# A change to a kernel

A Trainium2 kernel in Tile for eight cores. Each change is traced through the code before it is run; then its result is given, and at the end why.

## The reference

~~~python
import numpy as np
import jax
import jax.numpy as jnp
def _softmax(x, axis=-1):
    return jax.nn.softmax(x, axis=axis)
def _gelu(x):
    return jax.nn.gelu(x, approximate=True)
def _silu(x):
    return jax.nn.silu(x)
def _sigmoid(x):
    return jax.nn.sigmoid(x)
def _layernorm(x, axis=-1, eps=1e-05):
    m = jnp.mean(x, axis=axis, keepdims=True)
    v = jnp.var(x, axis=axis, keepdims=True)
    return (x - m) / jnp.sqrt(v + eps)
def _scatter_add(tgt, idx, src, axis=0):
    return tgt.at[idx].add(src)
def _segment_sum(src, seg, n):
    return jax.ops.segment_sum(src, seg, n)
kernel_name = 'mk_flamingo_gated_d1_seqx_r4_69a3da'
def setup_float32(seed: int=0):
    np.random.seed(seed)
    _w = jnp.asarray
    def _rec_inputs():
        import jax
        import jax.numpy as jnp
        _rk = jax.random.key(0)
        x = -0.000125 + 0.9999 * jax.random.normal(jax.random.fold_in(_rk, 1), (8, 256, 1024), jnp.float32)
        _lenS = 256 - jax.random.randint(jax.random.fold_in(_rk, 7), (8,), 0, max(1, 256 // 4) + 1, jnp.int32)
        _lenS2 = 256 - jax.random.randint(jax.random.fold_in(_rk, 8), (8,), 0, max(1, 256 // 4) + 1, jnp.int32)
        _ctx_4096P = jax.random.normal(jax.random.fold_in(_rk, 11), (8, 16, 1024), jnp.float32)
        _ctx_4096c = jax.random.dirichlet(jax.random.fold_in(_rk, 511), 0.3 * jnp.ones((16,), jnp.float32), (8, 256))
        _ctx_4096t = jnp.einsum('bsk,bkd->bsd', _ctx_4096c, _ctx_4096P)
        _ctx_4096t = _ctx_4096t * jax.lax.rsqrt(jnp.mean(jnp.square(_ctx_4096t)) + 1e-12) * 0.953939
        ctx_4096 = -1.52775e-05 + 0.999936 * (_ctx_4096t + 0.3 * jax.random.normal(jax.random.fold_in(_rk, 611), (8, 256, 1024), jnp.float32))
        _g = jax.random.normal(jax.random.fold_in(_rk, 9001), (2, 1), jnp.float32)
        _g = jnp.sign(_g) * jnp.maximum(jnp.abs(_g), 1.0) + (_g == 0) * 1.0
        g_xattn = _g[0]
        g_ffn = _g[1]
        return (x, ctx_4096, g_xattn, g_ffn)
    x, ctx_4096, g_xattn, g_ffn = _rec_inputs()
    def _L0_xattn_setup():
        import jax, jax.numpy as jnp
        import numpy as np
        B, C, D = (8, 256, 1024)
        GROUPS = 8
        ATTN_SCALE = 1.0
        RESID = 1.0
        EPS = 1e-05
        key = jax.random.key(0)
        ks = jax.random.split(key, 9)
        s = 1.0 / np.sqrt(C)
        return {'inp_q': jax.random.normal(ks[0], (B, C, D), jnp.float32), 'inp_k': jax.random.normal(ks[1], (B, C, D), jnp.float32), 'inp_v': jax.random.normal(ks[2], (B, C, D), jnp.float32), 'Wt': jax.random.normal(ks[3], (C, C), jnp.float32) * s, 'Wp': jax.random.normal(ks[4], (C, C), jnp.float32) * s, 'Wg': jax.random.normal(ks[5], (C, C), jnp.float32) * s, 'Wz': jax.random.normal(ks[6], (C, C // GROUPS), jnp.float32) * s, 'gn_w': jax.random.normal(ks[7], (C,), jnp.float32), 'gn_b': jax.random.normal(ks[8], (C,), jnp.float32)}
    _L0_xattn_all = _L0_xattn_setup()
    _L0_xattn_in = {k: v for k, v in _L0_xattn_all.items() if k in ('Wt', 'Wp', 'Wg', 'Wz', 'gn_w', 'gn_b')}
    del _L0_xattn_all
    def _L0_ffn_setup():
        import jax, jax.numpy as jnp
        import numpy as np
        IN_F = 1024
        OUT_F = 1024
        RANK = 8
        NUM_EXPERTS = 64
        TOP_K = 16
        ROUTER_DIM = 16
        ALPHA = 32
        SCALING = ALPHA / TOP_K
        BOTTLENECK = NUM_EXPERTS * RANK
        key = jax.random.key(0)
        ks = jax.random.split(key, 5)
        x = jax.random.normal(ks[0], (4, 1024, IN_F), dtype=jnp.float32)
        bound_a = float(np.sqrt(6.0 / IN_F))
        A_w = jax.random.uniform(ks[1], (BOTTLENECK, IN_F), jnp.float32, -bound_a, bound_a)
        B_w = jax.random.normal(ks[2], (OUT_F, BOTTLENECK), dtype=jnp.float32) * 0.02
        Wq_w = jax.random.normal(ks[3], (ROUTER_DIM, IN_F), dtype=jnp.float32) * 0.02
        keys = jax.random.normal(ks[4], (NUM_EXPERTS, ROUTER_DIM), dtype=jnp.float32) * 0.01
        return {'x': x, 'A_w': A_w, 'B_w': B_w, 'Wq_w': Wq_w, 'keys': keys}
    _L0_ffn_all = _L0_ffn_setup()
    _L0_ffn_in = {k: v for k, v in _L0_ffn_all.items() if k in ('A_w', 'B_w', 'Wq_w', 'keys')}
    del _L0_ffn_all
    return {'x': x, 'ctx_4096': ctx_4096, 'g_xattn': g_xattn, 'g_ffn': g_ffn, 'L0_xattn_Wt': _L0_xattn_in['Wt'], 'L0_xattn_Wp': _L0_xattn_in['Wp'], 'L0_xattn_Wg': _L0_xattn_in['Wg'], 'L0_xattn_Wz': _L0_xattn_in['Wz'], 'L0_xattn_gn_w': _L0_xattn_in['gn_w'], 'L0_xattn_gn_b': _L0_xattn_in['gn_b'], 'L0_ffn_A_w': _L0_ffn_in['A_w'], 'L0_ffn_B_w': _L0_ffn_in['B_w'], 'L0_ffn_Wq_w': _L0_ffn_in['Wq_w'], 'L0_ffn_keys': _L0_ffn_in['keys']}
def reference_float32(x, ctx_4096, g_xattn, g_ffn, L0_xattn_Wt, L0_xattn_Wp, L0_xattn_Wg, L0_xattn_Wz, L0_xattn_gn_w, L0_xattn_gn_b, L0_ffn_A_w, L0_ffn_B_w, L0_ffn_Wq_w, L0_ffn_keys):
    import jax
    import jax.numpy as jnp
    def _L0_xattn_ref(inp_q, inp_k, inp_v, Wt, Wp, Wg, Wz, gn_w, gn_b):
        import jax, jax.numpy as jnp
        import numpy as np
        B, C, D = (8, 256, 1024)
        GROUPS = 8
        ATTN_SCALE = 1.0
        RESID = 1.0
        EPS = 1e-05
        residual = inp_v * RESID
        t = jnp.einsum('oc,bcd->bod', Wt, inp_v)
        p = jnp.einsum('oc,bcd->bod', Wp, inp_q)
        g = jnp.einsum('oc,bcd->bod', Wg, inp_k)
        b, c, d = t.shape
        cg = c // GROUPS
        tg = t.reshape(b, GROUPS, cg * d)
        pg = p.reshape(b, GROUPS, cg * d)
        gg = g.reshape(b, GROUPS, cg * d)
        att = jnp.sum(pg * gg, axis=-1, keepdims=True) * ATTN_SCALE
        x = (att * tg).reshape(b, c, d)
        xg = x.reshape(b, GROUPS, cg, d)
        Wzg = Wz.reshape(GROUPS, cg, cg)
        y = jnp.einsum('goi,bgid->bgod', Wzg, xg).reshape(b, c, d)
        yg = y.reshape(b, GROUPS, cg * d)
        mu = jnp.mean(yg, axis=-1, keepdims=True)
        var = jnp.var(yg, axis=-1, keepdims=True)
        yn = ((yg - mu) * jax.lax.rsqrt(var + EPS)).reshape(b, c, d)
        return yn * gn_w[None, :, None] + gn_b[None, :, None] + residual
    def _L0_ffn_ref(x, A_w, B_w, Wq_w, keys):
        import jax, jax.numpy as jnp
        import numpy as np
        IN_F = 1024
        OUT_F = 1024
        RANK = 8
        NUM_EXPERTS = 64
        TOP_K = 16
        ROUTER_DIM = 16
        ALPHA = 32
        SCALING = ALPHA / TOP_K
        BOTTLENECK = NUM_EXPERTS * RANK
        q = jnp.einsum('bsd,rd->bsr', x, Wq_w)
        scores = jnp.einsum('bsr,er->bse', q, keys)
        top_vals, top_idx = jax.lax.top_k(scores, TOP_K)
        top_w = jax.nn.softmax(top_vals, axis=-1)
        gate = jnp.sum(jax.nn.one_hot(top_idx, NUM_EXPERTS, dtype=top_w.dtype) * top_w[..., None], axis=-2)
        z = jnp.einsum('bsd,nd->bsn', x, A_w)
        z = z.reshape(*z.shape[:-1], NUM_EXPERTS, RANK)
        z_gated = (z * gate[..., None]).reshape(*z.shape[:-2], BOTTLENECK)
        out = jnp.einsum('bsn,on->bso', z_gated, B_w) * SCALING
        return out
    x = x + jnp.tanh(g_xattn[0]) * _L0_xattn_ref(_layernorm(x, axis=-1), ctx_4096, ctx_4096, L0_xattn_Wt, L0_xattn_Wp, L0_xattn_Wg, L0_xattn_Wz, L0_xattn_gn_w, L0_xattn_gn_b)
    x = x + jnp.tanh(g_ffn[0]) * _L0_ffn_ref(_layernorm(x, axis=-1), L0_ffn_A_w, L0_ffn_B_w, L0_ffn_Wq_w, L0_ffn_keys)
    return x
_drawn_inputs = setup_float32
def setup_float32(seed=0):
    import zlib
    import numpy as np
    out = dict(_drawn_inputs(seed))
    spreads = {}
    factors = {}
    for name, (base, spread) in spreads.items():
        noise = np.random.default_rng([zlib.crc32(name.encode()), seed]).standard_normal(out[name].shape)
        drawn = base * np.exp(spread * noise) if base else spread * noise
        out[name] = jnp.asarray(drawn.astype(out[name].dtype))
    for name, factor in factors.items():
        out[name] = (out[name] * factor).astype(out[name].dtype)
    return out
def setup_inputs():
    return {k: jnp.asarray(v).astype(jnp.bfloat16) for k, v in setup_float32(0).items()}
def reference(**inputs):
    out = reference_float32(**{k: v.astype(jnp.float32) for k, v in inputs.items()})
    return jax.tree.map(lambda v: v.astype(jnp.bfloat16), out)
~~~

## The kernel

This version passes the check below.

~~~python
import concourse.bass as bass
from concourse import mybir
from concourse.libnrt import PhysicalAddress, get_dma_mask_from_physical, logical_to_physical_core_id
FP32 = mybir.dt.float32
BF16 = mybir.dt.bfloat16
ACT = mybir.ActivationFunctionType
ALU = mybir.AluOpType
ET = mybir.EngineType
P = 128
C, D, N, E, R = 256, 1024, 512, 64, 8
H = 512
AX = ("core_a", "core_b", "hbm")
ORDER = """
fill.4 cTp00 cTp01 cT00e cTp10 cT01e cTp11 cT10e xTp00 cT11e tgop xTp01 wzbg xT00e tgc01 S bn00 xT01e wzt M00
bn01 wzte tgc11 xTp10 xTp11 Sse xT10e wc ag0 bn11 wpp xve0 wce wgp bn10 M10 rx0 xT11e M01 SSg wgTe ag1 xve1
M11 tgc00 mh0 rx1 wpTe summ gates2 u00 gates hmg suma ml0 mh1 u01 sumb usq00 ml1 sumd T1h0 hc00 usq01 kt sumc
T1l0 kte tgc10 aS at0 gu0 qk aSe gvb0 ga0 u10 gwum gvc0 qke umg0 tfop saa0 bc2 u11 rch sac0 hc10 usq10 rs0
sab0 bS usq11 T1h1 sb0 bma0 T1l1 hc01 bSe su00 gu1 at1 gvb1 su01 ga1 x100 gvc1 rwb0 sab1 fill.1 xq000 saa1
var00 x101 res00 xq001 sac1 hc11 xq00e0 rs1 xq011 xq00e1 xq010 var01 xq01e1 umg1 xq01e0 sp00 sb1 bma1 bc3 tfg
sp01 vs0 su10 z000 mx0 r20 mr0 z010 sm0 my0 rt0 x110 ex0 z001 su11 ms0 ge0 xq10 rc0 z011 f0 xq10e zg00 var10
x111 sp10 zq00 zg01 xq11 zq00e var11 zq01 o0000 zq01e o0010 rwb1 xq11e o0011 vs1 o0001 y001 sp11 r21 o010 y000
mx1 mr1 o011 g0 rt1 my1 sm1 ms1 z100 y01 ex1 z101 ge1 z110 g1 rc1 f1 z111 zg10 zg11 zq10 zq10e zq11 o100 zq11e
o101 o110 y10 o111 g2 y11 g3
""".split()
ON_ACT = set("""
aSe cT00e cT01e cT10e mh0 mh1 qke su00 su01 su10 su11 wce wgTe xT00e xT01e xT10e xT11e xq00e0 xq10e xq11e
zq00e
""".split())
ON_POOL = set("""
gvc1 hc01 rt0 sac1 sb0 sb1 sumc sumd tfg tgc01 tgc10 tgc11 umg1 vs1 xve0
""".split())
def input_shard_spec():
    return {
        "x": (AX, None, None),
        "ctx_4096": (AX, None, None),
        "L0_ffn_A_w": (AX, None),
        "L0_ffn_B_w": (AX, None),
    }
def kernel(tc, ins, outs):
    nc = tc.nc
    out = outs[0]
    x_d = ins["x"][0]
    c_d = ins["ctx_4096"][0]
    v, s, g, te = nc.vector, nc.scalar, nc.gpsimd, nc.tensor
    HS = [slice(0, H), slice(H, D)]
    with tc.sbuf_pool(name="cst", bufs=1) as cp, tc.psum_pool(name="pa", bufs=7) as pa, tc.psum_pool(
        name="pw", bufs=1
    ) as pw:
        def ps(name, dt=FP32):
            return pa.tile([P, 512 if dt == FP32 else 1024], dt, name=name, tag="a")
        def sb(name, shape, dt=FP32):
            return cp.tile(shape, dt, name=name)
        def flat(t):
            return t.rearrange("p a b -> p (a b)")
        x_s = sb("x_s", [P, 2, D], BF16)
        c_s = sb("c_s", [P, 2, D], BF16)
        wt_n = sb("wt_n", [P, 2, C], BF16)
        wz_n = sb("wz_n", [P, 2, 32], BF16)
        wp_n = sb("wp_n", [P, 2, C], BF16)
        wg_n = sb("wg_n", [P, 2, C + 2], BF16)
        a_n = sb("a_n", [64, D], BF16)
        b_n = sb("b_n", [P, N], BF16)
        gnwb = sb("gnwb", [P, 2, 2], BF16)
        gts = sb("gts", [P, 2], BF16)
        keys_n = sb("keys_n", [E, 16], BF16)
        a_m = sb("a_m", [P, 576], BF16)
        a_r = sb("a_r", [P, 8, 576], BF16)
        wq_n = sb("wq_n", [16, P], BF16)
        b_m = sb("b_m", [P, 4, P], BF16)
        b_r = sb("b_r", [P, 8, 4, P], BF16)
        recv = sb("recv", [P, 8, 2, D], BF16)
        wu = sb("wu", [P, H], BF16)
        ident = sb("ident", [P, P], BF16)
        identf = sb("identf", [P, P])
        grp = sb("grp", [P, P])
        dum = sb("dum", [P, 2])
        mhalf = sb("mhalf", [P, 2])
        xT = sb("xT", [P, 8, C], BF16)
        cT = sb("cT", [P, 8, C + 2], BF16)
        with tc.collective(replica_groups=[list(range(8))], shared_outs=[a_r[:], b_r[:], recv[:]], sems=18) as cc, tc.manual_schedule():
            dma = nc.sync.dma_start
            def load(dst, nm):
                w = ins["L0_xattn_" + nm][:].rearrange("(t p) c -> p t c", p=P)
                dma(out=dst[:, :, 0 : w.shape[2]], in_=w)
            def rows_(dst, src, t, cols=slice(0, D)):
                dma(out=dst[:, t, cols], in_=src[t * P : (t + 1) * P, cols])
            for t in range(2):
                for h in range(2):
                    rows_(c_s, c_d, t, HS[h])
            rows_(x_s, x_d, 0, HS[0])
            rows_(x_s, x_d, 0, HS[1])
            load(wz_n, "Wz")
            load(wt_n, "Wt")
            rows_(x_s, x_d, 1, HS[0])
            rows_(x_s, x_d, 1, HS[1])
            load(wp_n, "Wp")
            load(wg_n, "Wg")
            dma(out=a_n[:], in_=ins["L0_ffn_A_w"][:])
            dma(out=b_n[:], in_=ins["L0_ffn_B_w"][:])
            with nc.allow_non_contiguous_dma(reason="tiny"):
                dma(out=keys_n[:], in_=ins["L0_ffn_keys"][:])
                dma(out=gnwb[:, 0, :], in_=ins["L0_xattn_gn_w"][:].rearrange("(t p) -> p t", p=P))
                dma(out=gnwb[:, 1, :], in_=ins["L0_xattn_gn_b"][:].rearrange("(t p) -> p t", p=P))
                dma(out=gts[:, 1:2], in_=ins["g_ffn"][:].partition_broadcast(P))
            v.memset(wu[:], 0.0)
            v.memset(dum[:], 0.0)
            s.activation(out=dum[:], in_=dum[:], func=ACT.Exp)
            g.memset(identf[:], 0.0)
            g.affine_select(out=identf[:], in_=identf[:], compare_op=ALU.not_equal, fill=1.0, base=0,
                            pattern=[[-1, P]], channel_multiplier=1)
            g.tensor_copy(out=ident[:], in_=identf[:])
            with nc.allow_non_contiguous_dma(reason="tiny"):
                g.dma_start(out=gts[:, 0:1], in_=ins["g_xattn"][:].partition_broadcast(P))
                pid = g.partition_id()
                g.dma_start(out=wq_n[:], in_=ins["L0_ffn_Wq_w"][:, bass.ds(pid * P, P)])
            v.memset(mhalf[:], -0.5)
            v.memset(grp[:], 0.0)
            for i in range(4):
                v.memset(grp[32 * i : 32 * i + 32, 32 * i : 32 * i + 32], 1.0 / 32.0)
            v.memset(cT[:, :, C : C + 2], 0.25)
            tiles = {}
            ops = {}
            def op(f):
                ops[f.__name__] = f
                return f
            def ev(name, dst, src):
                (s.copy if name in ON_ACT else v.tensor_copy)(out=dst, in_=src)
            def rpow(dst, src):
                g.tensor_tensor(out=dst, in0=src, in1=mhalf[:, 0 : dst.shape[1]], op=ALU.pow)
            def new(name, dt=FP32):
                tiles[name] = ps(name, dt)
                return tiles[name]
            def transp(name, n, src, rows=P, width=P):
                pt = new(name, BF16)
                for j in range(n):
                    te.transpose(pt[:, j * width : j * width + width], src(j), ident[0:width, 0:width])
                return pt
            def oct(pt):
                return pt[:].rearrange("p (a b) -> p a b", a=8)
            warm_t = pw.tile([P, H], FP32, name="warm_t", tag="w")
            def fill(n):
                for i in range(n):
                    te.matmul(warm_t[:], lhsT=wu[:, 0:P], rhs=wu[:], start=True, stop=True)
            def small(name, shape, dt=FP32):
                if name not in tiles:
                    tiles[name] = sb(name, shape, dt)
                return tiles[name]
            x1 = sb("x1", [P, 2, D], BF16)
            wzb = sb("wzb", [P, 2, P], BF16)
            wzT = sb("wzT", [P, 2, P], BF16)
            wcT_ = sb("wcT_", [P, 2, C], BF16)
            wpT_ = sb("wpT_", [P, 2, C], BF16)
            keysT = sb("keysT", [16, E], BF16)
            @op
            def wzbg():
                e = g if "wzbg" in ON_POOL else v
                for ot in range(2):
                    e.tensor_tensor(out=wzb[:, ot, :].rearrange("p (a b) -> p a b", a=4),
                                    in0=grp[:].rearrange("p (a b) -> p a b", a=4),
                                    in1=wz_n[:, ot, :].unsqueeze(1).to_broadcast([P, 4, 32]), op=ALU.mult)
            @op
            def wzt():
                transp("wzt", 2, lambda j: wzb[:, j, :])
            @op
            def wzte():
                s.activation(out=flat(wzT[:]), in_=tiles["wzt"][:, 0:256], func=ACT.Copy, scale=32.0)
            @op
            def wc():
                pt = new("wc")
                for ct in range(2):
                    for ot in range(2):
                        te.matmul(pt[:, ct * C + ot * P : ct * C + ot * P + P],
                                  lhsT=wt_n[:, ot, ct * P : ct * P + P], rhs=wzT[:, ot, :], start=True, stop=True)
            @op
            def wce():
                ev("wce", flat(wcT_[:]), tiles["wc"][:])
            @op
            def wpp():
                transp("wpp", 4, lambda j: wp_n[:, j % 2, (j // 2) * P : (j // 2) * P + P])
            @op
            def wpTe():
                ev("wpTe", flat(wpT_[:]), tiles["wpp"][:, 0:512])
            @op
            def aS():
                pt = new("aS", BF16)
                for j in range(8):
                    te.transpose(pt[:, j * 64 : j * 64 + 64], a_n[:, j * P : j * P + P], ident[0:64, 0:64])
            @op
            def aSe():
                ev("aSe", a_m[:, 0:512], tiles["aS"][:, 0:512])
            @op
            def kt():
                pt = new("kt", BF16)
                te.transpose(pt[0:16, 0:E], keys_n[:], ident[0:E, 0:E])
            @op
            def kte():
                src = tiles["kt"][0:16, 0:E]
                if "kte" in ON_ACT:
                    s.activation(out=keysT[:], in_=src, func=ACT.Copy, scale=32.0)
                else:
                    v.tensor_scalar(out=keysT[:], in0=src, scalar1=32.0, scalar2=None, op0=ALU.mult)
            @op
            def qk():
                pt = new("qk")
                te.matmul(pt[:, 0:E], lhsT=wq_n[:], rhs=keysT[:], start=True, stop=True)
            @op
            def qke():
                ev("qke", a_m[:, 512:576], tiles["qk"][:, 0:E])
            @op
            def bc2():
                cc.remote_dma_broadcast_einops(a_r[:], a_m[:], remote_sem=cc.sems[-2], repeat="R p f -> S p R f")
                cc.wait_inc(cc.sems[-2], 16, acquire=[a_r[:]])
            @op
            def bS():
                transp("bS", 4, lambda j: b_n[:, j * P : j * P + P])
            @op
            def bSe():
                ev("bSe", flat(b_m[:]), tiles["bS"][:, 0:512])
            @op
            def bc3():
                cc.remote_dma_broadcast_einops(b_r[:].rearrange("p r a b -> p r (a b)"), flat(b_m[:]),
                                               remote_sem=cc.sems[-1], repeat="R p f -> S p R f")
                cc.wait_inc(cc.sems[-1], 16, acquire=[b_r[:]])
            def wcT(ct, t):
                return wcT_[:, ct, t * P : t * P + P]
            def wpT(ct, t):
                return wpT_[:, ct, t * P : t * P + P]
            wgT = sb("wgT", [P, 2, C], BF16)
            @op
            def wgp():
                transp("wgp", 4, lambda j: wg_n[:, j % 2, (j // 2) * P : (j // 2) * P + P])
            @op
            def wgTe():
                ev("wgTe", flat(wgT[:]), tiles["wgp"][:, 0:512])
            tg = sb("tg", [P, 2])
            tf = sb("tf", [P, 1])
            xbn = sb("xbn", [P, 2, 12])
            xmv = sb("xmv", [P, 2, 2])
            xve = sb("xve", [P, 2])
            rx = sb("rx", [P, 2])
            SS = sb("SS", [P, 2, 2], BF16)
            Ss = sb("Ss", [P, 2])
            hm = sb("hm", [P, 2])
            hn = sb("hn", [P, 2])
            @op
            def tgop():
                s.activation(out=tg[:, 0:1], in_=gts[:, 0:1], func=ACT.Tanh)
            @op
            def tfop():
                s.activation(out=tg[:, 1:2], in_=gts[:, 1:2], func=ACT.Tanh)
            @op
            def tfg():
                e = g if "tfg" in ON_POOL else v
                e.tensor_scalar(out=tf[:], in0=tg[:, 1:2], scalar1=64.0, scalar2=None, op0=ALU.mult)
            @op
            def S():
                pt = new("S")
                for t in range(2):
                    for dt in range(8):
                        te.matmul(pt[:, t : t + 1], lhsT=cT[:, dt, t * P : t * P + P], rhs=cT[:, dt, C : C + 1],
                                  start=(dt == 0), stop=(dt == 7))
            @op
            def Sse():
                v.tensor_copy(out=Ss[:], in_=tiles["S"][:, 0:2])
            @op
            def SSg():
                g.tensor_copy(out=SS[:, :, 0], in_=Ss[:])
                g.tensor_tensor(out=SS[:, :, 1], in0=Ss[:], in1=SS[:, :, 0], op=ALU.subtract)
            @op
            def hmg():
                g.tensor_scalar(out=hm[:], in0=Ss[:], scalar1=tg[:, 0:1], scalar2=4.0 / D, op0=ALU.mult, op1=ALU.mult)
                g.tensor_tensor(out=hm[:], in0=hm[:], in1=xmv[:, :, 0], op=ALU.add)
                g.tensor_scalar(out=hn[:], in0=hm[:], scalar1=-1.0, scalar2=None, op0=ALU.mult)
            mh = sb("mh", [P, 2, C + 2], BF16)
            ml = sb("ml", [P, 2, C + 2], BF16)
            hc = sb("hc", [P, 2, D], BF16)
            ujk = sb("ujk", [P, H], BF16)
            ust = sb("ust", [P, 2, 4])
            nb = sb("nb", [P, 2])
            Gs = sb("Gs", [P, 4, 2])
            G1 = sb("G1", [P, 4])
            Gn = sb("Gn", [P, 2])
            @op
            def summ():
                pt = new("G")
                for k in range(2):
                    for t in range(2):
                        for ct in range(2):
                            te.matmul(pt[:, 4 * k + 2 * t : 4 * k + 2 * t + 2],
                                      lhsT=wcT(ct, t) if k else wgT[:, ct, t * P : t * P + P],
                                      rhs=SS[:, ct, :], start=(ct == 0), stop=(ct == 1))
            @op
            def suma():
                v.tensor_copy(out=flat(Gs[:]), in_=tiles["G"][:, 0:8])
            @op
            def sumb():
                e = g if "sumb" in ON_POOL else v
                e.tensor_tensor(out=G1[:], in0=Gs[:, :, 0], in1=Gs[:, :, 1], op=ALU.add)
            @op
            def sumc():
                e = g if "sumc" in ON_POOL else v
                for col, k in ((0, 4.0 / D), (1, 2.0 / D)):
                    e.tensor_scalar(out=ust[:, :, col], in0=G1[:, 2:4], scalar1=k, scalar2=None, op0=ALU.mult)
            @op
            def sumd():
                e = g if "sumd" in ON_POOL else v
                e.tensor_scalar(out=Gn[:], in0=G1[:, 0:2], scalar1=-1.0 / 64.0, scalar2=None, op0=ALU.mult)
                e.tensor_copy(out=wg_n[:, :, C], in_=Gn[:])
                e.tensor_tensor(out=wg_n[:, :, C + 1], in0=Gn[:], in1=wg_n[:, :, C], op=ALU.subtract)
            at = sb("at", [P, 2])
            junk = sb("junk", [P, C + 2], BF16)
            gwh = sb("gwh", [P, 2, 2])
            rc0 = sb("rc0", [P, 2])
            gwu = sb("gwu", [P, 2])
            sc = sb("sc", [P, 2])
            ck = sb("ck", [P, 2])
            @op
            def gates():
                e = g if "gates" in ON_POOL else v
                e.tensor_scalar(out=gwh[:, :, 0], in0=gnwb[:, 0, :], scalar1=tg[:, 0:1], scalar2=0.5, op0=ALU.mult,
                                op1=ALU.mult)
            @op
            def gates2():
                e = g if "gates2" in ON_POOL else v
                e.tensor_scalar(out=rc0[:], in0=gnwb[:, 1, :], scalar1=tg[:, 0:1], scalar2=None, op0=ALU.mult)
            @op
            def rch():
                g.tensor_tensor(out=rc0[:], in0=rc0[:], in1=hm[:], op=ALU.add)
            @op
            def gwum():
                g.tensor_scalar(out=gwu[:], in0=ust[:, :, 0], scalar1=-1.0, scalar2=None, op0=ALU.mult)
                g.tensor_tensor(out=gwh[:, :, 1], in0=gwu[:], in1=gwh[:, :, 0], op=ALU.mult)
            sq = sb("sq", [P, D], BF16)
            var = sb("var", [P, 2, 2])
            vsum = sb("vsum", [P, 2])
            r2 = sb("r2", [P, 2])
            def per_tile(t):
                tsl = slice(t * P, t * P + P)
                T = str(t)
                x1T = sb("x1T" + T, [P, 8, P], BF16)
                zg = sb("zg" + T, [P, N], BF16)
                zT = sb("zT" + T, [P, 4, P], BF16)
                y = sb("y" + T, [P, D], BF16)
                tiles["y" + T] = y
                gus = sb("gus" + T, [P, 3])
                gjk = sb("gjk" + T, [P, 2])
                gvr = sb("gvr" + T, [P, 1])
                rt = sb("rt" + T, [P, 1])
                av = sb("av" + T, [P, 1])
                aw = sb("aw" + T, [P, 2])
                umg = sb("umg" + T, [P, 1])
                rs = sb("rs" + T, [P, 1])
                m8 = sb("m8" + T, [P, 16])
                s1 = sb("s1" + T, [P, E])
                s2 = sb("s2" + T, [P, E])
                ex = sb("ex" + T, [P, E])
                sm = sb("sm" + T, [P, E])
                nm = sb("nm" + T, [P, 1])
                ge = sb("ge" + T, [P, E])
                ss = sb("ss" + T, [P, 1])
                f = sb("f" + T, [P, 1])
                def o(name):
                    def deco(fn):
                        ops[name] = fn
                        return fn
                    return deco
                def half_ops(h):
                    k = T + str(h)
                    d4 = slice(4 * h, 4 * h + 4)
                    def quad(pt):
                        return pt[:, 0:H].rearrange("p (a b) -> p a b", a=4)
                    @o("xTp" + k)
                    def _():
                        transp("xTp" + k, 4, lambda j: x_s[:, t, (4 * h + j) * P : (4 * h + j) * P + P])
                    @o("cTp" + k)
                    def _():
                        transp("cTp" + k, 4, lambda j: c_s[:, t, (4 * h + j) * P : (4 * h + j) * P + P])
                    @o("xT" + k + "e")
                    def _():
                        ev("xT" + k + "e", xT[:, d4, tsl], quad(tiles["xTp" + k]))
                    @o("cT" + k + "e")
                    def _():
                        ev("cT" + k + "e", cT[:, d4, tsl], quad(tiles["cTp" + k]))
                    @o("M" + k)
                    def _():
                        pt = new("M" + T) if h == 0 else tiles["M" + T]
                        for dt in range(4 * h, 4 * h + 4):
                            te.matmul(pt[:, 0 : C + 2], lhsT=xT[:, dt, tsl], rhs=cT[:, dt, :], start=(dt == 0),
                                      stop=(dt == 7))
                half_ops(0)
                half_ops(1)
                def bn_ops(h):
                    @o("bn" + T + str(h))
                    def _():
                        v.bn_stats(out=xbn[:, t, 6 * h : 6 * h + 6], in_=x_s[:, t, HS[h]])
                bn_ops(0)
                bn_ops(1)
                @o("ag" + T)
                def _():
                    v.bn_aggr(out=xmv[:, t, :], in_=xbn[:, t, :])
                @o("xve" + T)
                def _():
                    e = g if "xve" + T in ON_POOL else v
                    e.tensor_scalar(out=xve[:, t : t + 1], in0=xmv[:, t, 1:2], scalar1=1e-5, scalar2=None,
                                    op0=ALU.add)
                @o("rx" + T)
                def _():
                    rpow(rx[:, t : t + 1], xve[:, t : t + 1])
                def h_ops(h):
                    k = T + str(h)
                    hch = hc[:, t, HS[h]]
                    @o("tgc" + k)
                    def _():
                        ch = c_s[:, t, HS[h]]
                        if "tgc" + k in ON_POOL:
                            g.tensor_tensor(out=hch, in0=ch, in1=tg[:, 0:1].to_broadcast([P, H]), op=ALU.mult)
                        elif "tgc" + k in ON_ACT:
                            s.activation(out=hch, in_=ch, func=ACT.Identity, scale=tg[:, 0:1])
                        else:
                            v.tensor_scalar(out=hch, in0=ch, scalar1=tg[:, 0:1], scalar2=None, op0=ALU.mult)
                    @o("hc" + k)
                    def _():
                        e = g if "hc" + k in ON_POOL else v
                        e.tensor_tensor(out=hch, in0=hch, in1=x_s[:, t, HS[h]], op=ALU.add)
                h_ops(0)
                h_ops(1)
                @o("mh" + T)
                def _():
                    src = tiles["M" + T][:, 0 : C + 2]
                    if "mh" + T in ON_ACT:
                        s.activation(out=mh[:, t, :], in_=src, func=ACT.Identity, scale=rx[:, t : t + 1])
                    else:
                        v.tensor_scalar(out=mh[:, t, :], in0=src, scalar1=rx[:, t : t + 1], scalar2=None,
                                        op0=ALU.mult)
                def u_ops(h):
                    k = T + str(h)
                    @o("u" + k)
                    def _():
                        pt = new("u" + k)
                        for ct in range(2):
                            te.matmul(pt[:], lhsT=wcT(ct, t), rhs=c_s[:, ct, HS[h]], start=(ct == 0), stop=(ct == 1))
                    @o("usq" + k)
                    def _():
                        s.activation(out=ujk[:], in_=tiles["u" + k][:], func=ACT.Square, scale=1.0 / 64.0,
                                     accum_out=ust[:, t, 2 + h : 3 + h])
                    x1h = x1[:, t, HS[h]]
                    @o("su" + k)
                    def _():
                        if "su" + k in ON_ACT:
                            s.activation(out=x1h, in_=tiles["u" + k][:], func=ACT.Identity, scale=sc[:, t : t + 1],
                                         bias=nb[:, t : t + 1])
                        else:
                            v.tensor_scalar(out=x1h, in0=tiles["u" + k][:], scalar1=sc[:, t : t + 1],
                                            scalar2=nb[:, t : t + 1], op0=ALU.mult, op1=ALU.add)
                    @o("x1" + k)
                    def _():
                        v.tensor_tensor(out=x1h, in0=x1h, in1=hc[:, t, HS[h]], op=ALU.add)
                    def x1T_part(i):
                        q = 2 * h + i
                        n = "xq" + k + str(i)
                        @o(n)
                        def _():
                            transp(n, 2, lambda j: x1[:, t, (2 * q + j) * P : (2 * q + j) * P + P])
                        @o("xq" + k + "e" + str(i))
                        def _():
                            ev("xq" + k + "e" + str(i), flat(x1T[:, 2 * q : 2 * q + 2, :]), tiles[n][:, 0:C])
                    if t:
                        @o("xq" + k)
                        def _():
                            transp("xq" + k, 4, lambda j: x1[:, t, (4 * h + j) * P : (4 * h + j) * P + P])
                        @o("xq" + k + "e")
                        def _():
                            ev("xq" + k + "e", flat(x1T[:, 4 * h : 4 * h + 4, :]), tiles["xq" + k][:, 0:H])
                    else:
                        x1T_part(0)
                        x1T_part(1)
                    @o("sp" + k)
                    def _():
                        pt = new("sp" + T) if h == 0 else tiles["sp" + T]
                        for dt in range(4 * h, 4 * h + 4):
                            te.matmul(pt[:, 0:E], lhsT=x1T[:, dt, :], rhs=a_r[:, dt, 512:576], start=(dt == 0),
                                      stop=(dt == 7))
                    def z_part(c):
                        @o("z" + k + str(c))
                        def _():
                            zk = "z" + T + "ab"[c]
                            pt = new(zk) if h == 0 else tiles[zk]
                            for dt in range(4 * h, 4 * h + 4):
                                te.matmul(pt[:, 0:C], lhsT=x1T[:, dt, :],
                                          rhs=a_r[:, 4 * c : 4 * c + 4, dt * 64 : dt * 64 + 64],
                                          start=(dt == 0), stop=(dt == 7))
                    z_part(0)
                    z_part(1)
                u_ops(0)
                u_ops(1)
                @o("ml" + T)
                def _():
                    v.scalar_tensor_tensor(out=ml[:, t, :], in0=tiles["M" + T][:, 0 : C + 2],
                                           scalar=rx[:, t : t + 1], in1=mh[:, t, :], op0=ALU.mult, op1=ALU.subtract)
                def t1_ops(k, w):
                    @o("T1" + k + T)
                    def _():
                        pt = new("T1" + T) if k == "h" else tiles["T1" + T]
                        for ct in range(2):
                            te.matmul(pt[:, 0 : C + 2], lhsT=wpT(ct, t), rhs=w[:, ct, :],
                                      start=(k == "h" and ct == 0), stop=(k == "l" and ct == 1))
                t1_ops("h", mh)
                t1_ops("l", ml)
                @o("at" + T)
                def _():
                    v.scalar_tensor_tensor(out=junk[:], in0=tiles["T1" + T][:, 0 : C + 2], scalar=64.0,
                                           in1=wg_n[:, t, :], op0=ALU.mult, op1=ALU.mult, accum_out=at[:, t : t + 1])
                @o("gu" + T)
                def _():
                    pt = new("gp" + T)
                    te.matmul(pt[:, 0:4], lhsT=grp[:], rhs=ust[:, t, :], start=True, stop=True)
                @o("gvb" + T)
                def _():
                    v.tensor_copy(out=gus[:, 0:2], in_=tiles["gp" + T][:, 0:2])
                    v.tensor_scalar(out=gjk[:], in0=tiles["gp" + T][:, 2:4], scalar1=1.0, scalar2=0.0, op0=ALU.mult,
                                    op1=ALU.add, accum_out=gus[:, 2:3])
                @o("gvc" + T)
                def _():
                    e = g if "gvc" + T in ON_POOL else v
                    if e is v:
                        e.scalar_tensor_tensor(out=gvr[:], in0=gus[:, 1:2], scalar=gus[:, 1:2], in1=gus[:, 2:3],
                                               op0=ALU.mult, op1=ALU.subtract, reverse1=True)
                    else:
                        e.tensor_tensor(out=gvr[:], in0=gus[:, 1:2], in1=gus[:, 1:2], op=ALU.mult)
                        e.tensor_tensor(out=gvr[:], in0=gus[:, 2:3], in1=gvr[:], op=ALU.subtract)
                @o("ga" + T)
                def _():
                    te.matmul(new("ga" + T)[:, 0:1], lhsT=grp[:], rhs=at[:, t : t + 1], start=True, stop=True)
                def ga_():
                    return tiles["ga" + T][:, 0:1]
                @o("saa" + T)
                def _():
                    v.scalar_tensor_tensor(out=av[:], in0=ga_(), scalar=ga_(), in1=gvr[:], op0=ALU.mult, op1=ALU.mult)
                @o("sab" + T)
                def _():
                    v.tensor_tensor(out=aw[:], in0=ga_().to_broadcast([P, 2]), in1=gwh[:, t, :], op=ALU.mult)
                @o("sac" + T)
                def _():
                    e = g if "sac" + T in ON_POOL else v
                    e.tensor_scalar(out=av[:], in0=av[:], scalar1=0.0, scalar2=1e-5, op0=ALU.max, op1=ALU.add)
                @o("rs" + T)
                def _():
                    rpow(rs[:], av[:])
                @o("sb" + T)
                def _():
                    e = g if "sb" + T in ON_POOL else v
                    e.tensor_tensor(out=sc[:, t : t + 1], in0=aw[:, 0:1], in1=rs[:], op=ALU.mult)
                @o("umg" + T)
                def _():
                    e = g if "umg" + T in ON_POOL else v
                    e.tensor_tensor(out=umg[:], in0=ust[:, t, 0:1], in1=gus[:, 0:1], op=ALU.subtract)
                @o("rwb" + T)
                def _():
                    v.scalar_tensor_tensor(out=ck[:, t : t + 1], in0=umg[:], scalar=sc[:, t : t + 1],
                                           in1=rc0[:, t : t + 1], op0=ALU.mult, op1=ALU.add)
                @o("bma" + T)
                def _():
                    v.scalar_tensor_tensor(out=nb[:, t : t + 1], in0=rs[:], scalar=aw[:, 1:2], in1=hn[:, t : t + 1],
                                           op0=ALU.mult, op1=ALU.add)
                def var_ops(h):
                    @o("var" + T + str(h))
                    def _():
                        s.activation(out=sq[:, HS[h]], in_=x1[:, t, HS[h]], func=ACT.Square,
                                     accum_out=var[:, t, h : h + 1])
                var_ops(0)
                var_ops(1)
                vst = vsum[:, t : t + 1]
                @o("rt" + T)
                def _():
                    e = g if "rt" + T in ON_POOL else v
                    e.tensor_tensor(out=rt[:], in0=r2[:, t : t + 1], in1=tf[:], op=ALU.mult)
                @o("vs" + T)
                def _():
                    if "vs" + T in ON_POOL:
                        g.tensor_tensor(out=vst, in0=var[:, t, 0:1], in1=var[:, t, 1:2], op=ALU.add)
                        g.tensor_scalar(out=vst, in0=vst, scalar1=1e-5 * D, scalar2=None, op0=ALU.add)
                    else:
                        v.scalar_tensor_tensor(out=vst, in0=var[:, t, 0:1], scalar=1e-5 * D, in1=var[:, t, 1:2],
                                               op0=ALU.add, op1=ALU.add)
                @o("r2" + T)
                def _():
                    rpow(r2[:, t : t + 1], vsum[:, t : t + 1])
                @o("mx" + T)
                def _():
                    v.max(out=m8[:, 0:8], in_=tiles["sp" + T][:, 0:E])
                @o("mr" + T)
                def _():
                    v.match_replace(out=s1[:], in_to_replace=m8[:, 0:8], in_values=tiles["sp" + T][:, 0:E],
                                    imm_value=-3e38)
                @o("my" + T)
                def _():
                    v.max(out=m8[:, 8:16], in_=s1[:])
                @o("ms" + T)
                def _():
                    v.match_replace(out=s2[:], in_to_replace=m8[:, 8:16], in_values=s1[:], imm_value=-3e38)
                if t == 0:
                    @o("sm" + T)
                    def _():
                        v.tensor_scalar(out=sm[:], in0=tiles["sp" + T][:, 0:E], scalar1=m8[:, 0:1], scalar2=None,
                                        op0=ALU.subtract)
                    @o("ex" + T)
                    def _():
                        s.activation(out=ex[:], in_=sm[:], func=ACT.Exp, scale=r2[:, t : t + 1])
                else:
                    @o("sm" + T)
                    def _():
                        g.tensor_tensor(out=nm[:], in0=m8[:, 0:1], in1=r2[:, t : t + 1], op=ALU.mult)
                        g.tensor_scalar(out=nm[:], in0=nm[:], scalar1=-1.0, scalar2=None, op0=ALU.mult)
                    @o("ex" + T)
                    def _():
                        s.activation(out=ex[:], in_=tiles["sp" + T][:, 0:E], func=ACT.Exp, bias=nm[:],
                                     scale=r2[:, t : t + 1])
                @o("ge" + T)
                def _():
                    v.scalar_tensor_tensor(out=ge[:], in0=s2[:], scalar=-2.9e38, in1=ex[:], op0=ALU.is_le,
                                           op1=ALU.mult, accum_out=ss[:])
                @o("rc" + T)
                def _():
                    v.reciprocal(out=f[:], in_=ss[:])
                @o("f" + T)
                def _():
                    v.tensor_tensor(out=f[:], in0=f[:], in1=rt[:], op=ALU.mult)
                def g_ops(h):
                    k = T + str(h)
                    zsl, esl = slice(h * C, h * C + C), slice(h * 32, h * 32 + 32)
                    @o("zg" + k)
                    def _():
                        v.scalar_tensor_tensor(
                            out=zg[:, zsl].rearrange("p (e r) -> p e r", r=R),
                            in0=tiles["z" + T + "ab"[h]][:, 0:C].rearrange("p (e r) -> p e r", r=R), scalar=f[:],
                            in1=ge[:, esl].unsqueeze(2).to_broadcast([P, 32, R]), op0=ALU.mult, op1=ALU.mult)
                    @o("zq" + k)
                    def _():
                        transp("zq" + k, 2, lambda j: zg[:, (2 * h + j) * P : (2 * h + j) * P + P])
                    @o("zq" + k + "e")
                    def _():
                        ev("zq" + k + "e", flat(zT[:, 2 * h : 2 * h + 2, :]), tiles["zq" + k][:, 0:C])
                    def o_mm(pt, first, j, blocks):
                        for nt in range(2 * j, 2 * j + 2):
                            te.matmul(pt, lhsT=zT[:, nt, :], rhs=b_r[:, blocks, nt, :], start=(first and nt == 0),
                                      stop=(nt == 3))
                    def o_part(j):
                        @o("o" + k + str(j))
                        def _():
                            pt = tiles["o" + k] if j else new("o" + k)
                            o_mm(pt[:], True, j, slice(4 * h, 4 * h + 4))
                    def o_quarter(c, j):
                        n = "o" + k + str(c)
                        @o(n + str(j))
                        def _():
                            pt = tiles[n] if j or not c else new(n)
                            o_mm(pt[:, 0:C], bool(c), j, slice(4 * h + 2 * c, 4 * h + 2 * c + 2))
                    ckt = ck[:, t : t + 1]
                    if k == "00":
                        @o("res" + k)
                        def _():
                            te.matmul(new("o000")[:, 0:C], lhsT=ident[:], rhs=x1[:, t, 0:C], start=True, stop=False)
                        for c in range(2):
                            for j in range(2):
                                o_quarter(c, j)
                        @o("y000")
                        def _():
                            s.activation(out=y[:, 0:C], in_=tiles["o000"][:, 0:C], func=ACT.Identity, bias=ckt)
                        @o("y001")
                        def _():
                            v.scalar_tensor_tensor(out=y[:, C:H], in0=tiles["o001"][:, 0:C], scalar=ckt,
                                                   in1=x1[:, t, C:H], op0=ALU.add, op1=ALU.add)
                    else:
                        o_part(0)
                        o_part(1)
                        @o("y" + k)
                        def _():
                            v.scalar_tensor_tensor(out=y[:, HS[h]], in0=tiles["o" + k][:], scalar=ckt,
                                                   in1=x1[:, t, HS[h]], op0=ALU.add, op1=ALU.add)
                g_ops(0)
                g_ops(1)
            per_tile(0)
            per_tile(1)
            GROUPS = [(1,), (2, 4), (3, 5), (6, 7)]
            GROUP_OF = {r: i for i, grp_ in enumerate(GROUPS) for r in grp_}
            def gather(t, h):
                rows = slice(t * P, t * P + P)
                y = tiles["y" + str(t)]
                for arm in tc.SwitchCoreId([ET.Pool, ET.SP]):
                    rank = arm.logical % 8
                    root = PhysicalAddress.from_phys(
                        logical_to_physical_core_id(arm.logical - rank, arm.node_id_4, trn_type="TRN2"))
                    if rank:
                        mask = get_dma_mask_from_physical(arm.pa.phys, root.phys)
                        if GROUP_OF[rank] > 1:
                            ends = y[0:1, HS[h].start : HS[h].stop : H - 1]
                            g.tensor_copy(out=ends, in_=ends)
                        cc.remote_dma(recv[:, rank, t, HS[h]], y[:, HS[h]],
                                      remote_sem=cc.sems[8 * t + 4 * h + GROUP_OF[rank]], pid=root.pnc,
                                      routing_id=root.rid, dma_engine_mask=mask)
                    else:
                        def others(k, i):
                            ranks = GROUPS[i]
                            rk = slice(ranks[0], ranks[-1] + 1, max(1, ranks[-1] - ranks[0]))
                            cc.wait_inc(cc.sems[8 * t + 4 * k + i], sum(16 if r < 4 else 8 for r in ranks),
                                        acquire=[recv[:, r, t, HS[k]] for r in ranks])
                            dma(out=out[rk, rows, HS[k]].rearrange("b p d -> p b d"), in_=recv[:, rk, t, HS[k]])
                        cc.wait_entry_barrier(synchronizes=[recv[:, :, t, HS[h]]])
                        dma(out=out[0, rows, HS[h]], in_=y[:, HS[h]])
                        if t:
                            late = ()
                        else:
                            late = (2, 3)
                        if h and not t:
                            for i in late:
                                others(0, i)
                        for i in range(len(GROUPS)):
                            if h or i not in late:
                                others(h, i)
            for t in range(2):
                for h in range(2):
                    ops["g" + str(2 * t + h)] = lambda t=t, h=h: gather(t, h)
            for name in ORDER:
                if name[0:5] == "fill.":
                    fill(int(name[5:]))
                else:
                    ops.pop(name)()
            assert not ops, ops.keys()
~~~

## The check

Each version is built for the chip and then run in the instruction-level simulator with its race detector on. The run must end, and the outputs must be finite and agree with the reference within bounds. A version can fail by a data race, a semaphore race, a deadlock, NaN or inf, wrong values, a read of memory that it has not written, or a refusal by the build. The simulator fills memory that was never written with NaN and refuses most reads of bytes that still belong to an earlier tile. Tile gives a tile its slot at its first write; tiles of one tag take their slots in the order in which the code first writes them, while other ready work may be reordered; a deadlock over slots is found when the kernel is built.

## Change 1, to the kernel above

~~~diff
--- before.py
+++ after.py
@@ -11,23 +11,22 @@
 H = 512
 AX = ("core_a", "core_b", "hbm")
 ORDER = """
-fill.4 cTp00 cTp01 cT00e cTp10 cT01e cTp11 cT10e xTp00 cT11e tgop xTp01 wzbg xT00e tgc01 S bn00 xT01e wzt M00
-bn01 wzte tgc11 xTp10 xTp11 Sse xT10e wc ag0 bn11 wpp xve0 wce wgp bn10 M10 rx0 xT11e M01 SSg wgTe ag1 xve1
-M11 tgc00 mh0 rx1 wpTe summ gates2 u00 gates hmg suma ml0 mh1 u01 sumb usq00 ml1 sumd T1h0 hc00 usq01 kt sumc
-T1l0 kte tgc10 aS at0 gu0 qk aSe gvb0 ga0 u10 gwum gvc0 qke umg0 tfop saa0 bc2 u11 rch sac0 hc10 usq10 rs0
-sab0 bS usq11 T1h1 sb0 bma0 T1l1 hc01 bSe su00 gu1 at1 gvb1 su01 ga1 x100 gvc1 rwb0 sab1 fill.1 xq000 saa1
-var00 x101 res00 xq001 sac1 hc11 xq00e0 rs1 xq011 xq00e1 xq010 var01 xq01e1 umg1 xq01e0 sp00 sb1 bma1 bc3 tfg
-sp01 vs0 su10 z000 mx0 r20 mr0 z010 sm0 my0 rt0 x110 ex0 z001 su11 ms0 ge0 xq10 rc0 z011 f0 xq10e zg00 var10
-x111 sp10 zq00 zg01 xq11 zq00e var11 zq01 o0000 zq01e o0010 rwb1 xq11e o0011 vs1 o0001 y001 sp11 r21 o010 y000
-mx1 mr1 o011 g0 rt1 my1 sm1 ms1 z100 y01 ex1 z101 ge1 z110 g1 rc1 f1 z111 zg10 zg11 zq10 zq10e zq11 o100 zq11e
-o101 o110 y10 o111 g2 y11 g3
+fill.4 cTp00 cTp01 cT00e cTp10 cT01e cTp11 cT10e xTp00 cT11e tgop xTp01 wzbg xT00e tgc10 S bn01 xT01e wzt M00
+Sse wzte bn00 tgc00 xTp10 xTp11 xT10e wc ag0 bn11 wpp SSg xT11e wgp M10 bn10 xve0 wce rx0 M01 wgTe ag1 tgc11
+M11 xve1 hc00 mh0 rx1 summ hc10 wpTe u00 suma gates ml0 mh1 hmg u01 sumb tgc01 usq00 ml1 T1h0 gates2 kt aS
+usq01 sumd sumc T1l0 T1h1 kte gwum aSe at0 gu0 qk T1l1 gvb0 qke ga0 tfop gvc0 u11 bc2 tfg saa0 rch sac0 u10
+at1 usq11 rs0 sab0 hc01 ga1 bS usq10 sb0 bma0 hc11 su00 su01 fill.1 gu1 gvb1 bSe x100 gvc1 x101 fill.2 xq000
+var00 bc3 xq001 saa1 xq010 xq00e0 xq011 sac1 xq00e1 var01 xq01e0 rs1 xq01e1 sp00 sab1 sp01 sb1 vs0 res00 bma1
+umg0 z001 mx0 r20 su10 mr0 sm0 z000 umg1 my0 rt0 ex0 ms0 x110 z010 su11 ge0 xq10 rc0 f0 z011 zg00 xq10e x111
+var10 zq00 zg01 sp10 xq11 var11 zq00e zq01 rwb0 o0010 zq01e o0000 xq11e vs1 o0011 o0001 r21 y001 sp11 o010
+y000 mx1 mr1 o011 g0 my1 rt1 ms1 sm1 z100 y01 z101 ex1 ge1 z110 g1 rc1 f1 rwb1 z111 zg10 zg11 zq10 zq10e zq11
+o100 zq11e o101 o110 y10 o111 g2 y11 g3
 """.split()
 ON_ACT = set("""
-aSe cT00e cT01e cT10e mh0 mh1 qke su00 su01 su10 su11 wce wgTe xT00e xT01e xT10e xT11e xq00e0 xq10e xq11e
-zq00e
+aSe bSe kte mh0 mh1 qke su01 su10 su11 wce wgTe wpTe xT00e xT01e xT10e xT11e xq10e
 """.split())
 ON_POOL = set("""
-gvc1 hc01 rt0 sac1 sb0 sb1 sumc sumd tfg tgc01 tgc10 tgc11 umg1 vs1 xve0
+gates gates2 gvc1 hc11 rt0 rt1 sac1 sb0 sb1 sumc tfg tgc00 tgc10 umg0 umg1 vs1 xve0 xve1
 """.split())
 def input_shard_spec():
     return {
@@ -58,14 +57,14 @@
         wz_n = sb("wz_n", [P, 2, 32], BF16)
         wp_n = sb("wp_n", [P, 2, C], BF16)
         wg_n = sb("wg_n", [P, 2, C + 2], BF16)
-        a_n = sb("a_n", [64, D], BF16)
+        a_n = sb("a_n", [P, D], BF16)
         b_n = sb("b_n", [P, N], BF16)
         gnwb = sb("gnwb", [P, 2, 2], BF16)
         gts = sb("gts", [P, 2], BF16)
-        keys_n = sb("keys_n", [E, 16], BF16)
+        keys_n = sb("keys_n", [P, P], BF16)
         a_m = sb("a_m", [P, 576], BF16)
         a_r = sb("a_r", [P, 8, 576], BF16)
-        wq_n = sb("wq_n", [16, P], BF16)
+        wq_n = sb("wq_n", [P, P], BF16)
         b_m = sb("b_m", [P, 4, P], BF16)
         b_r = sb("b_r", [P, 8, 4, P], BF16)
         recv = sb("recv", [P, 8, 2, D], BF16)
@@ -79,6 +78,9 @@
         cT = sb("cT", [P, 8, C + 2], BF16)
         with tc.collective(replica_groups=[list(range(8))], shared_outs=[a_r[:], b_r[:], recv[:]], sems=18) as cc, tc.manual_schedule():
             dma = nc.sync.dma_start
+            v.memset(keys_n[:], 0.0)
+            v.memset(wq_n[:], 0.0)
+            v.memset(a_n[64:P, :], 0.0)
             def load(dst, nm):
                 w = ins["L0_xattn_" + nm][:].rearrange("(t p) c -> p t c", p=P)
                 dma(out=dst[:, :, 0 : w.shape[2]], in_=w)
@@ -95,10 +97,10 @@
             rows_(x_s, x_d, 1, HS[1])
             load(wp_n, "Wp")
             load(wg_n, "Wg")
-            dma(out=a_n[:], in_=ins["L0_ffn_A_w"][:])
+            dma(out=a_n[0:64, :], in_=ins["L0_ffn_A_w"][:])
             dma(out=b_n[:], in_=ins["L0_ffn_B_w"][:])
             with nc.allow_non_contiguous_dma(reason="tiny"):
-                dma(out=keys_n[:], in_=ins["L0_ffn_keys"][:])
+                dma(out=keys_n[0:E, 0:16], in_=ins["L0_ffn_keys"][:])
                 dma(out=gnwb[:, 0, :], in_=ins["L0_xattn_gn_w"][:].rearrange("(t p) -> p t", p=P))
                 dma(out=gnwb[:, 1, :], in_=ins["L0_xattn_gn_b"][:].rearrange("(t p) -> p t", p=P))
                 dma(out=gts[:, 1:2], in_=ins["g_ffn"][:].partition_broadcast(P))
@@ -112,7 +114,7 @@
             with nc.allow_non_contiguous_dma(reason="tiny"):
                 g.dma_start(out=gts[:, 0:1], in_=ins["g_xattn"][:].partition_broadcast(P))
                 pid = g.partition_id()
-                g.dma_start(out=wq_n[:], in_=ins["L0_ffn_Wq_w"][:, bass.ds(pid * P, P)])
+                g.dma_start(out=wq_n[0:16, :], in_=ins["L0_ffn_Wq_w"][:, bass.ds(pid * P, P)])
             v.memset(mhalf[:], -0.5)
             v.memset(grp[:], 0.0)
             for i in range(4):
@@ -150,7 +152,7 @@
             wzT = sb("wzT", [P, 2, P], BF16)
             wcT_ = sb("wcT_", [P, 2, C], BF16)
             wpT_ = sb("wpT_", [P, 2, C], BF16)
-            keysT = sb("keysT", [16, E], BF16)
+            keysT = sb("keysT", [P, E], BF16)
             @op
             def wzbg():
                 e = g if "wzbg" in ON_POOL else v
@@ -182,19 +184,19 @@
                 ev("wpTe", flat(wpT_[:]), tiles["wpp"][:, 0:512])
             @op
             def aS():
-                pt = new("aS", BF16)
+                pt = new("aS")
                 for j in range(8):
-                    te.transpose(pt[:, j * 64 : j * 64 + 64], a_n[:, j * P : j * P + P], ident[0:64, 0:64])
+                    te.matmul(pt[:, j * 64 : j * 64 + 64], lhsT=a_n[:, j * P : j * P + P], rhs=ident[:, 0:64],
+                              start=True, stop=True)
             @op
             def aSe():
                 ev("aSe", a_m[:, 0:512], tiles["aS"][:, 0:512])
             @op
             def kt():
-                pt = new("kt", BF16)
-                te.transpose(pt[0:16, 0:E], keys_n[:], ident[0:E, 0:E])
+                te.matmul(new("kt")[:, 0:E], lhsT=keys_n[:], rhs=ident[:, 0:E], start=True, stop=True)
             @op
             def kte():
-                src = tiles["kt"][0:16, 0:E]
+                src = tiles["kt"][:, 0:E]
                 if "kte" in ON_ACT:
                     s.activation(out=keysT[:], in_=src, func=ACT.Copy, scale=32.0)
                 else:
~~~

### Trace

1. The diff, in order.
- `ORDER` is rewritten: the issue order of every op, the lifetimes of PSUM tiles of tag "a" (7 slots), and `fill.1` plus a new `fill.2` on `warm_t`.
- `ON_ACT`: adds `bSe kte wpTe`; drops the three `cT` evictions, `su00`, `xq00e0`, `xq11e`, `zq00e`.
- `ON_POOL`: adds `gates gates2 hc11 rt1 tgc00 umg0 xve1`; drops `hc01 sumd tgc01 tgc11`.
- `a_n`, `keys_n`, `wq_n`, `keysT` grow to 128 partitions; `keys_n` becomes 128 wide.
- Three vector memsets come before the loads; three DMAs now fill sub-rectangles.
- `aS` and `kt` become matmuls against `ident[:, 0:64]` into FP32 tiles; `kte` reads all 128 partitions.

2. Is every op still named once? Families: `z` has 000 to 111 (8), `zg` 4, `zq` 4 with 4 evictions, `o` has 0000, 0001, 0010, 0011, 010, 011, 100, 101, 110, 111, `y` has 000, 001, 01, 10, 11, `bn` 4, `tgc` 4, `hc` 4, `usq` 4, `su` 4, `x1` 4, `g` 4. Singles such as `rch`, `gwum`, `SSg`, `rwb0`, `rwb1`, `umg0`, `umg1`, `tfg`, `res00`, `bc2` and `bc3` are present. `assert not ops` holds and no pop meets a missing key.

3. Do live PSUM tiles exceed 7? First trips: `cTp00 cTp01` make 2, `cT00e` leaves 1, and the count stays at 2 until `S`, `wzt`, `M0`. At `M00`, after `xT01e`, S, wzt and M0 are live (3). After `Sse`, `wzte`, `xTp10`, `xTp11`: 3. `xT10e wc wpp` gives M0, xTp11, wc, wpp (4); `xT11e wgp M10` gives M0, wc, wpp, wgp, M1 (5). `wce`, `wgTe`, `summ`: M0, wpp, M1, G (4).

4. Middle trip: `wpTe u00 suma ml0 u01 ml1` leaves u00 and u01. `T1h0 kt aS T1h1` gives u00, u01, T10, kt, aS, T11 (6). `kte aSe at0` leaves 3. `gu0 qk` makes 5; `gvb0 qke ga0 u11 u10` makes u00, u01, T11, ga0, u11, u10 (6). `at1 sab0` leaves 4, `ga1 bS` makes 6. `su00 su01 gu1 gvb1 bSe` leaves u11, u10, ga1 (3). `xq000 xq001 xq010` make 6; `xq00e0` precedes `xq011`, so again 6.

5. Last stretch: evictions bring it to 3, `sp00` 4, `sab1` 3, `res00` 4, `z001` 5, `su10` and `sm0` bring 3, `z000` 4, `su11` 3, `xq10` 4. Later `zq00 sp10 xq11 zq01` and `o0010` peak at 5, and tile 1 repeats a smaller pattern. The maximum is 6 of 7 slots, each freeing op being named before the next allocation that could need it. No slot deadlock.

6. Does any op read before its writer? The moved ones:
- `S` and `M00` follow all four `cT..e`; columns C and C+1 come from the early memset.
- `ag0` follows `bn01` and `bn00`; `ag1` follows `bn11` and `bn10`; `rx1` follows `xve1`.
- `summ` follows `wce`, `wgTe`, `SSg`. `T1h0` follows `mh0 mh1 wpTe`; `T1l0` follows `ml0 ml1`.
- `at0` reads all 258 columns of `wg_n`; `sumd` precedes it and follows `sumb`.
- `gu0` reads `ust[:, 0, :]`: `usq00 usq01 sumc` are earlier. `gu1` follows `usq11 usq10`.
- `gwum` follows `sumc` and `gates`; `sab0` follows `gwum`; `rch` follows `gates2` and `hmg`.
- `hc01` follows `tgc01`, `hc11` follows `tgc11`, and `x101` follows `su01` and `hc01`.
- `y000 y001` follow `rwb0`, which follows `umg0`, `sb0`, `rch`; `y10` follows `rwb1`.
- `rt0` follows `r20` and `tfg`; `rt1` and `sm1` follow `r21`.
All hold.

7. Do accumulation groups survive the interleaving? M0 opens at `M00` and ends at `M01`, with `wc`, `wpp`, `wgp`, `M10` between them in other tiles. `res00` opens o000; `o0000` and `o0001` add with start false. The Trainium skill says a `first_mm` clears bits in its own 2 KiB bank only; each tile owns one bank. `o0010` starts its own o001 before `o0000`, which is harmless. The groups are intact.

8. Are the new engine placements legal? The Trainium skill bars GpSimd from PSUM. `gates`, `gates2`, `umg0`, `xve1`, `rt1`, `tgc00`, `hc11` read `gnwb`, `tg`, `ust`, `gus`, `xmv`, `r2`, `tf`, `c_s`, `hc`, `x_s`: all SBUF. `bSe`, `wpTe`, `kte` on ScalarE read PSUM and write bf16 SBUF, legal. `sumd` on VectorE uses SBUF only.

9. Who writes the enlarged operands? `a_n[64:P, :]` is zeroed and `a_n[0:64, :]` loaded: disjoint, together complete. `keys_n` is zeroed whole, then `[0:E, 0:16]` is loaded; `wq_n` is zeroed, then `[0:16, :]`. Could the memset land after the DMA? It is traced first, so Tile tracks the write-after-write and makes the DMA wait; the memsets wait for nothing, so the sync queue cannot stall for ever.

10. Values of `aS`: lhsT `a_n[:, j*128:+128]` is [128,128], rhs `ident[:, 0:64]` is [128,64]. Out[m, r] = a_n[r, 128j+m] for r<64; rows 64..127 multiply zeros, finite. For j=0 columns 0:64, j=3 192:256, j=7 448:512: FP32, 2048 bytes, exactly one bank. Each `start=True` clears bits but not data, and nothing accumulates across j, so all eight pieces stay. `ident` comes from the GpSimd copy, before.

11. Values of `kt`: out[m, e] = keys_n[e, m], for 128 m, nonzero only for m<16. `keysT` is [128,64], fully written by `kte` with scale 32. `qk` contracts 128 rows; rows 16..127 are zero times zero. The result equals the 16-row product. The moves by one-hot columns are exact.

12. Remote traffic: `a_m[:, 0:512]` from `aSe` and `[:, 512:576]` from `qke` precede `bc2`; `bSe` precedes `bc3`. Each core sends before its own `wait_inc` of 16, in the same order on all cores, and `sp00` follows `bc2`, `o0010` follows `bc3`. `g0` follows `y000` and `y001`, `g1` follows `y01`, `g2` follows `y10`, `g3` follows `y11`. Gather code and semaphore counts are untouched.

13. Weighing: no fault survived. The riskiest new access is the contraction over 128 rows of `wq_n` and `keys_n`, where memory not written would be read; `v.memset(keys_n[:], 0.0)` and `v.memset(wq_n[:], 0.0)`, traced before the loads, close it. The forecast is that the version passes.

Verdict before the run: it passes the check (chance of passing: 90 in 100).

### Result

The version passed the check.

## Why change 1 passed

A near version gave wrong values:

~~~text
AssertionError: relative error 3.134200e-02 > 2e-2
assert 0.031341996512561664 < 0.02
~~~

From that version to this one:

~~~diff
--- before.py
+++ after.py
@@ -79,4 +79,7 @@
         with tc.collective(replica_groups=[list(range(8))], shared_outs=[a_r[:], b_r[:], recv[:]], sems=18) as cc, tc.manual_schedule():
             dma = nc.sync.dma_start
+            v.memset(keys_n[:], 0.0)
+            v.memset(wq_n[:], 0.0)
+            v.memset(a_n[64:P, :], 0.0)
             def load(dst, nm):
                 w = ins["L0_xattn_" + nm][:].rearrange("(t p) c -> p t c", p=P)
@@ -113,7 +116,4 @@
                 pid = g.partition_id()
                 g.dma_start(out=wq_n[0:16, :], in_=ins["L0_ffn_Wq_w"][:, bass.ds(pid * P, P)])
-            v.memset(keys_n[:], 0.0)
-            v.memset(wq_n[:], 0.0)
-            v.memset(a_n[64:P, :], 0.0)
             v.memset(mhalf[:], -0.5)
             v.memset(grp[:], 0.0)
~~~

The most fragile place is the padding. `kt` and `qk` now contract 128 rows, so outside the loaded rectangles `keys_n` and `wq_n` must be finite and add nothing to the products, as zeros do, and inside them they must hold the weights. `v.memset(keys_n[:], 0.0)` and `v.memset(wq_n[:], 0.0)` clear whole tiles, and stand before `dma(out=keys_n[0:E, 0:16], ...)` and `g.dma_start(out=wq_n[0:16, :], ...)`. Tile orders overlapping writes as the code writes them, so the load lands last, and the padded rows add zero times zero.

The near version has the same memsets after those loads. They are just as well ordered, but the zeros land last and erase both router weights. `keysT`, `qk` and `a_m[:, 512:576]` become zero, so every score is zero and the gate no longer depends on the token. Everything stays finite and nothing races; the message is `relative error 3.134200e-02 > 2e-2`. The third moved line, `v.memset(a_n[64:P, :], 0.0)`, is harmless in either place, because `dma(out=a_n[0:64, :], ...)` writes other rows.

The deciding rule is the code's write order as Tile keeps it; the message fits it but names no buffer. The attention branch and the residual do not use these weights, so a small error is likely what their loss gives; the split of the error was not run.

The trace in hindsight. The forecast was right. Step 9 decided it: "It is traced first, so Tile tracks the write-after-write and makes the DMA wait". Steps 10 and 11 then give the right products with the padding at zero. The PSUM counts recount to a peak of 6 of 7 slots, and the `aS` tile to 2048 bytes, one bank. The weighing named the danger of the padded rows as memory not written only; the near version shows the other danger of the same lines, finite zeros written over loaded weights, which step 9's order also excludes. The result settles the doubts about slots, moved reads and engine placement in the simulator; a chip was not run.

To carry over. When a change zero-pads a tile that a DMA also fills in part, check which write to the overlapping bytes comes last in the code: a memset of the whole tile must precede the load, while one on disjoint rows may stand anywhere before the first read.
